# A change to a kernel

A Trainium2 kernel in raw Bass. Each change is traced through the code before it is run; then its result is given, and at the end why.

## The kernel

This version passes the check below. Parts that the changes do not touch are left out, as marked.

~~~python
from contextlib import ExitStack
import concourse.bass as bass
from concourse import mybir
F32 = mybir.dt.float32
I32 = mybir.dt.int32
ALU = mybir.AluOpType
ACT = mybir.ActivationFunctionType
X_AXIS = mybir.AxisListType.X
P = 128
LN_EPS = 1e-5
L2_EPS = 1e-12
QK_SCALE = 10.0
MASKED = -1.0e30
RSQRT_MAGIC = float(0x5F3759DF)
NORM_LINKS = 14
def ds(start, size):
    return bass.ds(start, size)
class Link:
    def __init__(self, engine, sem, base):
        self.engine, self.sem, self.base, self.n = engine, sem, base, 0
    def __call__(self, instruction):
        self.n += 1
        instruction.then_inc(self.sem, 1)
        self.engine.wait_ge(self.sem, self.base + self.n)
def sandwich_kernel(nc, x, w_qkv, w_out, ln_g, ln_b, Wq, Wk, Wv, q_scale, k_scale, Wo, gate_w, gate_b,
                    w1, b1, w2, b2, out):
    NB, S, E = x.shape
    ST = S // P
    NT = NB * ST
    H1 = 16
    D1 = E // H1
    H2, _, D2 = q_scale.shape
    NP = H2 * D2 // P
    NE, _, FF = w1.shape
    FC = FF // P
    assert E == P and ST == 2 and D2 * 2 == P and H2 == 2 * NP
    CT = 4
    NCH = NT // CT
    CW = CT * P
    ctx = ExitStack()
    with ctx:
        def sb(name, shape, dt=F32):
            return ctx.enter_context(nc.sbuf_tensor(name, shape, dt))
        def sem(name):
            return ctx.enter_context(nc.semaphore(name))
        bank = [ctx.enter_context(nc.psum_tensor(f"bank{i}", [P, 512], F32)) for i in range(8)]
        xres = sb("xres", [P, NT * P])
        hTres = sb("hTres", [P, NT * P])
# ... lines 49 to 51 left out
        wout_sb = sb("wout_sb", [P, E])
# ... lines 53 to 67 left out
        ident = sb("ident", [P, P])
        headmask = sb("headmask", [P, H1])
# ... lines 70 to 73 left out
        mv = sb("mv", [P, CT, 2])
        pad = sb("pad", [P, 64])
        bst3 = sb("bst3", [P, 3, ST, 6])
        mv3 = sb("mv3", [P, 3, ST, 2])
        rstd3 = sb("rstd3", [P, 3, ST])
        epsln = sb("epsln", [P, 1])
# ... lines 80 to 84 left out
        xh = sb("xh", [P, ST, P])
        xT = sb("xT", [P, S])
        qT = sb("qT", [P, S])
        kT = sb("kT", [P, S])
        kz = sb("kz", [P, H1, S])
        vaug = sb("vaug", [P, ST, H1, D1 + 1])
        nmax = sb("nmax", [P, 4, ST])
        prob = sb("prob", [P, 3, ST, S])
        probT = sb("probT", [P, 2, ST, S])
        rsum = sb("rsum", [P, ST, H1])
        onat = sb("onat", [P, ST, P])
        oT = sb("oT", [P, S])
        tmp = sb("tmp", [P, CT, P])
# ... lines 98 to 117 left out
        hid = sb("hid", [P, 2, FC, CW])
# ... lines 119 to 121 left out
        s_x, s_wa, s_wb, s_wc, s_vec, s_out = (sem(n) for n in ("s_x", "s_wa", "s_wb", "s_wc", "s_vec", "s_out"))
        s_vz, s_const, s_zero, s_vcol_ps, s_vcols, s_spread, s_nat_ps, s_nat = (
            sem(n) for n in ("s_vz", "s_const", "s_zero", "s_vcol_ps", "s_vcols", "s_spread", "s_nat_ps", "s_nat"))
        s_cst1 = sem("s_cst1")
        s_link = sem("s_link")
        a_xh, a_xT_ps, a_xT, a_qk_ps, a_v_ps, a_qT, a_kT, a_kz, a_v = (
            sem("a_" + n) for n in ("xh", "xT_ps", "xT", "qk_ps", "v_ps", "qT", "kT", "kz", "v"))
        a_s, a_nmax, a_exp, a_t, a_pT, a_pv, a_onat, a_oT_ps, a_oT, a_y, a_ydone, a_link = (
            sem("a_" + n) for n in ("s", "nmax", "exp", "t", "pT", "pv", "onat", "oT_ps", "oT", "y", "ydone", "link"))
# ... lines 131 to 134 left out
        b_mv, b_lnv, b_rstd = ([sem(f"b_{n}{i}") for i in range(3)] for n in ("mv", "lnv", "rstd"))
# ... lines 136 to 139 left out
        XQ = 4
# ... lines 141 to 170 left out
        def _(pool):
# ... lines 172 to 176 left out
            nc.gpsimd.memset(eps12[:, :], L2_EPS).then_inc(s_const, 1)
            nc.gpsimd.memset(epsln[:, :], LN_EPS).then_inc(s_const, 1)
            pool.wait_ge(s_cst1, 3)
            nc.gpsimd.affine_select(out=ident[:, :], in_=ident[:, :], compare_op=ALU.not_equal, fill=1.0,
                                    base=0, pattern=[[-1, P]], channel_multiplier=1).then_inc(s_const, 1)
            nc.gpsimd.affine_select(out=headmask[:, :], in_=headmask[:, :], compare_op=ALU.is_ge, fill=0.0,
                                    base=0, pattern=[[-D1, H1]], channel_multiplier=1).then_inc(s_cst1, 1)
            pool.wait_ge(s_cst1, 4)
            nc.gpsimd.affine_select(out=headmask[:, :], in_=headmask[:, :], compare_op=ALU.is_ge, fill=0.0,
                                    base=D1 - 1, pattern=[[D1, H1]], channel_multiplier=-1).then_inc(s_const, 1)
            nc.gpsimd.affine_select(out=causal[:, 1, :], in_=causal[:, 1, :], compare_op=ALU.is_ge, fill=MASKED,
                                    base=0, pattern=[[-1, P]], channel_multiplier=1).then_inc(s_const, 1)
            pool.wait_ge(s_const, 7)
            HG = 4
            def mask_keys(b):
                pool.wait_ge(a_kT, b + 1)
                for j in range(H1 // HG):
                    nc.gpsimd.tensor_tensor(
                        kz[:, HG * j:HG * (j + 1), :],
                        kT[:, :].unsqueeze(1).broadcast_to([P, HG, S]),
                        headmask[:, HG * j:HG * (j + 1)].unsqueeze(2).broadcast_to([P, HG, S]),
                        ALU.mult).then_inc(a_kz, 1)
            with pool.Fori(0, NB) as b:
                mask_keys(b)
            def b_normalize(b, p):
                pool.wait_ge(b_rec, b * NP + (p + 1))
                for t in range(2):
                    pr = prob2[:, (2 * p + t) % 4, :].rearrange("q (n s) -> q n s", n=3)
                    nc.gpsimd.tensor_tensor(pr, pr, rblk[:, p % 2, t, :].unsqueeze(2).broadcast_to([P, 3, P]),
                                            ALU.mult).then_inc(b_pn, 1)
            def b_keep_input(b):
                pool.wait_ge(b_h2T, b + 1)
                nc.gpsimd.tensor_copy(hTres[:, ds(b * S, S)], h2T[:, :]).then_inc(b_res, 1)
            for p in range(NP):
                b_normalize(0, p)
# ... lines 212 to 218 left out
        def carry_wait():
            carried[0] += 1
            nc.vector.memset(pad[:, carried[0] % 64:carried[0] % 64 + 1], 0.0)
        def rsqrt_steps(link, n, var, eps):
            v, t, i, a, y = (q[:, 0:n] for q in (rs_v, rs_t, rs_i, rs_a, rs_y))
            link(nc.vector.tensor_scalar_add(v, var, eps))
            link(nc.vector.tensor_single_scalar(t, v.bitcast(I32), 1, ALU.arith_shift_right))
            link(nc.vector.tensor_scalar(i, t, -1.0, RSQRT_MAGIC, ALU.mult, ALU.add))
            guess = i.bitcast(F32)
            for step in range(3):
                yy = guess if step == 0 else y
                link(nc.vector.tensor_tensor(a, yy, yy, ALU.mult))
                link(nc.vector.scalar_tensor_tensor(a, a, -0.5, v, ALU.mult, ALU.mult))
                link(nc.vector.scalar_tensor_tensor(y, a, 1.5, yy, ALU.add, ALU.mult))
        def norm_stats(link, tiles):
            n = len(tiles)
            for i, tile in enumerate(tiles):
                last = nc.vector.bn_stats(bst[:, i, :], tile)
            link(last)
            carry_wait()
            for i in range(n):
                last = nc.vector.bn_aggr(mv[:, i, :], bst[:, i, :])
            link(last)
            rsqrt_steps(link, n, mv[:, 0:n, 1], LN_EPS)
        def normalize(dst, src, i):
            return nc.vector.tensor_scalar(dst, src, mv[:, i, 0:1], rs_y[:, i:i + 1], ALU.subtract, ALU.mult)
        SB, TB = bank[0:3], bank[3:5]
        QK, VX, OB = bank[5], bank[6], bank[7]
        O1 = OB[:, 0:ST * H1 * (D1 + 1)].rearrange("p (i h d) -> p i h d", i=ST, h=H1)
        S2, T2 = bank[0:2], bank[3:5]
        QK2, N2, OV2, Y2 = bank[5], bank[6], bank[7], bank[2]
        HB, EB = bank[0:4], bank[4:6]
        BLOCKS = ((0, 0), (1, 0), (1, 1))
        @block.tensor
        def _(pe):
            pe.sem_inc(c_e, 1)
            pe.wait_ge(s_const, 7)
            pe.wait_ge(s_vec, 16 * 6)
            nc.tensor.transpose(bank[0][:, 0:P], vrows[:, :], ident[:, :]).then_inc(s_vcol_ps, 1)
            pe.wait_ge(s_spread, 1)
            for i in range(3):
# ... lines 260 to 263 left out
            def a_turn_x(b):
                pe.wait_ge(a_xh, b + 1)
                for i in range(ST):
                    last = nc.tensor.transpose(VX[:, (ST + i) * P:(ST + i + 1) * P], xh[:, i, :], ident[:, :])
                last.then_inc(a_xT_ps, 1)
            def a_project(b):
                pe.wait_ge(a_xT, b + 1)
                nc.tensor.matmul(QK[:, 0:S], wqkv_sb[:, 0:E], xT[:, :], start=True, stop=True)
                nc.tensor.matmul(QK[:, S:2 * S], wqkv_sb[:, E:2 * E], xT[:, :], start=True, stop=True).then_inc(a_qk_ps, 1)
                for i in range(ST):
                    last = nc.tensor.matmul(VX[:, i * P:(i + 1) * P], xT[:, i * P:(i + 1) * P],
                                            wqkv_sb[:, 2 * E:3 * E], start=True, stop=True)
                last.then_inc(a_v_ps, 1)
            def a_batch(b, last_batch):
                pe.wait_ge(a_qT, b + 1)
                for k in range(H1 + 3):
                    if k < H1:
                        if k % 4 == 0:
                            pe.wait_ge(a_kz, b * 4 + (k // 4 + 1))
                        if k >= 3:
                            pe.wait_ge(a_exp, b * H1 + (k - 2))
                        for i in range(ST):
                            last = nc.tensor.matmul(SB[k % 3][:, i * S:(i + 1) * S], qT[:, i * P:(i + 1) * P],
                                                    kz[:, k, :], start=True, stop=True)
                        last.then_inc(a_s, 1)
                    h = k - 2
                    if 0 <= h < H1:
                        pe.wait_ge(a_exp, b * H1 + (h + 1))
                        if h == 1:
                            pe.wait_ge(a_ydone, b + 1)
                        for j in range(ST):
                            for i in range(ST):
                                last = nc.tensor.transpose(TB[h % 2][:, j * S + i * P:j * S + (i + 1) * P],
                                                           prob[:, h % 3, i, j * P:(j + 1) * P], ident[:, :])
                        last.then_inc(a_t, 1)
                    h = k - 3
                    if 0 <= h:
                        if h == 0:
                            pe.wait_ge(a_v, b + 1)
                        pe.wait_ge(a_pT, b * H1 + (h + 1))
                        for i in range(ST):
                            for j in range(ST):
                                last = nc.tensor.matmul(O1[:, i, h, :], probT[:, h % 2, j, i * P:(i + 1) * P],
                                                        vaug[:, j, h, :], start=(j == 0), stop=(j == ST - 1))
                        last.then_inc(a_pv, 1)
                if not last_batch:
                    a_turn_x(b + 1)
                pe.wait_ge(a_onat, b + 1)
                for i in range(ST):
                    last = nc.tensor.transpose(TB[0][:, i * P:(i + 1) * P], onat[:, i, :], ident[:, :])
                last.then_inc(a_oT_ps, 1)
                if not last_batch:
                    a_project(b + 1)
                pe.wait_ge(a_oT, b + 1)
                for i in range(ST):
                    last = nc.tensor.matmul(TB[1][:, i * P:(i + 1) * P], oT[:, i * P:(i + 1) * P], wout_sb[:, :],
                                            start=True, stop=True)
                last.then_inc(a_y, 1)
            a_turn_x(0)
            a_project(0)
            with pe.Fori(0, NB - 1) as b:
                a_batch(b, False)
            a_batch(NB - 1, True)
            pe.wait_ge(s_wb, 16 * 6)
            def b_turn_x(b, start):
                pe.wait_ge(b_xh, b + 1)
                if not start:
                    pe.wait_ge(b_ln, b * NP)
                for i in range(ST):
                    last = nc.tensor.transpose(N2[:, i * P:(i + 1) * P], xh[:, i, :], ident[:, :])
                last.then_inc(b_hT_ps, 1)
            def b_project_qk(b, p):
                if p == 0:
                    pe.wait_ge(b_hT, b + 1)
                pe.wait_ge(b_k, b * NP + p)
                w = slice(p * P, (p + 1) * P)
                nc.tensor.matmul(QK2[:, 0:S], wq_sb[:, w], hT[:, :], start=True, stop=True)
                nc.tensor.matmul(QK2[:, S:2 * S], wk_sb[:, w], hT[:, :], start=True, stop=True).then_inc(b_qk_ps, 1)
            def b_project_v(b, p, early):
                if not early:
                    pe.wait_ge(b_oT, b * NP + (p - 3))
                for i in range(ST):
                    last = nc.tensor.matmul(OV2[:, S + i * P:S + (i + 1) * P], hT[:, i * P:(i + 1) * P],
                                            wv_sb[:, p * P:(p + 1) * P], start=True, stop=True)
                last.then_inc(b_v_ps, 1)
            def b_norms(b, p):
                pe.wait_ge(b_sq, b * NP + (p + 1))
                nc.tensor.matmul(N2[:, :], blockones[:, :], sq[:, :, :].rearrange("p a s -> p (a s)"),
                                 start=True, stop=True).then_inc(b_n_ps, 1)
            def b_scores(b, p, t, first):
                h = 2 * p + t
                if h >= 2 or not first:
                    pe.wait_ge(b_m, b * H2 + (h - 1))
                nc.tensor.matmul(S2[t][:, 0:P], qTs[:, p % 2, 0:P], kpair[:, p % 2, t, 0:P], start=True, stop=True)
                nc.tensor.matmul(S2[t][:, P:3 * P], qTs[:, p % 2, P:2 * P], kpair[:, p % 2, t, :],
                                 start=True, stop=True).then_inc(b_s, 1)
            def b_turn_probs(b, p, first):
                for t in range(2):
                    h = 2 * p + t
                    pe.wait_ge(b_pn, b * H2 + (h + 1))
                    if t == 0 and not first:
                        pe.wait_ge(b_pT, b * H2 + h)
                    for n in range(3):
                        last = nc.tensor.transpose(T2[t][:, n * P:(n + 1) * P], prob2[:, h % 4, n * P:(n + 1) * P],
                                                   ident[:, :])
                    last.then_inc(b_t, 1)
            def b_values(b, p, first):
                if not first:
                    pe.wait_ge(b_oT, b * NP + p)
                pe.wait_ge(b_pT, b * H2 + 2 * (p + 1))
                for j in range(ST):
                    for t in range(2):
                        last = nc.tensor.matmul(OV2[t * D2:(t + 1) * D2, j * P:S], vpair[:, p % 4, j, t * D2:(t + 1) * D2],
                                                prob2T[:, p % 2, t, 2 * j * P:(2 + j) * P], start=(j == 0), stop=(j == 1))
                last.then_inc(b_pv, 1)
            YN = Y2[:, 0:S]
# ... lines 380 to 410 left out
            def back(b, p, n):
                return (b, p - n) if p >= n else (b - 1, p - n + NP)
# ... lines 413 to 455 left out
            def c_up(ch, e):
                for c in range(FC):
                    if e >= 1:
                        pe.wait_ge(c_hid, ch * (NE * FC) + ((e - 1) * FC + c + 1))
                    nc.tensor.matmul(HB[c][:, :], w1_sb[:, e, c * P:(c + 1) * P], hTres[:, ds(ch * CW, CW)],
                                     start=True, stop=True).then_inc(c_h, 1)
# ... lines 462 to 479 left out
        def _(act):
            act.sem_inc(b_gbs, 1)
            nc.scalar.preload_act_table_set("natural_log_exp_and_others")
            def a_load_batch(b):
                act.wait_ge(a_xT_ps, b + 1)
                nc.scalar.copy(xT[:, :], VX[:, S:2 * S]).then_inc(a_xT, 1)
            def a_load_qk(b):
                act.wait_ge(a_qk_ps, b + 1)
                nc.scalar.copy(kT[:, :], QK[:, S:2 * S]).then_inc(a_kT, 1)
                nc.scalar.mul(qT[:, :], QK[:, 0:S], float(D1) ** -0.5).then_inc(a_qT, 1)
            def a_batch(b, last_batch):
                for k in range(H1):
                    act.wait_ge(a_nmax, b * H1 + (k + 1))
                    if k >= 3:
                        act.wait_ge(a_t, b * H1 + (k - 2))
                    for i in range(ST):
                        last = nc.scalar.activation(prob[:, k % 3, i, :], SB[k % 3][:, i * S:(i + 1) * S], ACT.Exp,
                                                    bias=nmax[:, k % 4, i:i + 1], scale=1.0)
                    last.then_inc(a_exp, 1)
                if not last_batch:
                    a_load_batch(b + 1)
                act.wait_ge(a_oT_ps, b + 1)
                nc.scalar.copy(oT[:, :], TB[0][:, 0:S]).then_inc(a_oT, 1)
                if not last_batch:
                    a_load_qk(b + 1)
            a_load_batch(0)
            a_load_qk(0)
            with act.Fori(0, NB - 1) as b:
                a_batch(b, False)
            a_batch(NB - 1, True)
            def b_turned_x(b):
                act.wait_ge(b_hT_ps, b + 1)
                nc.scalar.activation(hT[:, :], N2[:, 0:S], ACT.Identity, bias=vcols[:, R_B:R_B + 1],
                                     scale=vcols[:, R_G:R_G + 1]).then_inc(b_hT, 1)
            def b_out(b, p, first):
                if p == 0 and not first:
                    act.wait_ge(b_y, b)
                act.wait_ge(b_pv, b * NP + (p + 1))
                nc.scalar.copy(oT2[:, p, :], OV2[:, 0:S]).then_inc(b_oT, 1)
            def b_squares(b, p):
                act.wait_ge(b_qk_ps, b * NP + (p + 1))
                nc.scalar.activation(sq[:, :, :], QK2[:, :].rearrange("p (a s) -> p a s", a=2), ACT.Square).then_inc(b_sq, 1)
            def b_norms(b, p):
                act.wait_ge(b_v_ps, b * NP + (p + 1))
                nc.scalar.copy(vpair[:, p % 4, :, :], OV2[:, S:2 * S].rearrange("p (j d) -> p j d", j=ST)).then_inc(b_v, 1)
                act.wait_ge(b_n_ps, b * NP + (p + 1))
                norm = rr[:, :, :].rearrange("p a s -> p (a s)")
                nc.scalar.activation(norm, N2[:, :], ACT.Ln, bias=eps12[:, :], scale=1.0).then_inc(b_ln, 1)
                act.wait_ge(b_ln, b * NP + (p + 1))
                nc.scalar.activation(norm, norm, ACT.Exp, scale=-0.5).then_inc(b_rr, 1)
            def b_exp_pair(b, p):
                for t in range(2):
                    h = 2 * p + t
                    act.wait_ge(b_m, b * H2 + (h + 1))
                    nc.scalar.activation(prob2[:, h % 4, 0:P], smask[:, h % 4, 0:P], ACT.Exp,
                                         bias=nmax2[:, h % 4, 0:1], scale=-1.0, accum_out=sums[:, p % 2, t, 0:1])
                    nc.scalar.activation(prob2[:, h % 4, P:3 * P], smask[:, h % 4, P:3 * P], ACT.Exp,
                                         bias=nmax2[:, h % 4, 1:2], scale=-1.0, accum_out=sums[:, p % 2, t, 1:2]
                                         ).then_inc(b_exp, 1)
            def b_rsqrt(which, n):
                act.wait_ge(b_mv[which], n)
                r = rstd3[:, which, :]
                nc.scalar.activation(r, mv3[:, which, :, 1], ACT.Ln, bias=epsln[:, :], scale=1.0).then_inc(b_lnv[which], 1)
                act.wait_ge(b_lnv[which], n)
                nc.scalar.activation(r, r, ACT.Exp, scale=-0.5).then_inc(b_rstd[which], 1)
# ... lines 545 to 556 left out
            def b_epilogue_mid(b, step):
                if step == 3:
                    b_rsqrt(2, b + 1)
                if step == 5:
                    act.wait_ge(b_glog, b + 1)
                    nc.scalar.activation(gnorm[:, :, :], glog[:, :, :], ACT.Exp).then_inc(b_gexp, 1)
# ... lines 563 to 596 left out
            with act.Fori(0, NCH) as ch:
                for e in range(NE):
                    for c in range(FC):
                        act.wait_ge(c_h, ch * (NE * FC) + (e * FC + c + 1))
                        if c == 0:
                            act.wait_ge(c_e, ch * NE + max(e, 1))
                        nc.scalar.activation(hid[:, e % 2, c, :], HB[c][:, :], ACT.Gelu_apprx_tanh,
                                             bias=vcols[:, R_B1 + e * FC + c:R_B1 + e * FC + c + 1],
                                             scale=1.0).then_inc(c_hid, 1)
        @block.vector
        def _(dve):
# ... lines 608 to 610 left out
            nc.vector.memset(vaug[:, :, :, D1:D1 + 1], 1.0)
            nc.vector.memset(blockones[:, :], 0.0)
            link0(nc.vector.memset(kpair[:, :, :, :], 0.0))
            nc.vector.memset(blockones[0:D2, 0:D2], 1.0).then_inc(s_const, 1)
            nc.vector.memset(blockones[D2:P, D2:P], 1.0).then_inc(s_const, 1)
            dve.wait_ge(s_vcol_ps, 1)
            link0(nc.vector.tensor_copy(vcols[:, :], bank[0][:, 0:P]))
# ... lines 618 to 625 left out
            nc.vector.tensor_copy(gbnat[:, 0:1], gbnat[:, 0:1]).then_inc(s_nat, 1)
            def x_tile(b, i):
                return xres[:, ds((b * ST + i) * P, P)]
            def a_norm_x(b, link):
                norm_stats(link, [x_tile(b, i) for i in range(ST)])
                for i in range(ST):
                    last = normalize(xh[:, i, :], x_tile(b, i), i)
                last.then_inc(a_xh, 1)
            def a_values(b):
                dve.wait_ge(a_v_ps, b + 1)
                nc.vector.tensor_copy(vaug[:, :, :, 0:D1], VX[:, 0:S].rearrange("p (i h d) -> p i h d", i=ST, h=H1)
                                      ).then_inc(a_v, 1)
            def a_turned(b, h):
                dve.wait_ge(a_t, b * H1 + (h + 1))
                if h >= 2:
                    dve.wait_ge(a_pv, b * H1 + (h - 1))
                nc.vector.tensor_copy(probT[:, h % 2, :, :], TB[h % 2][:, :].rearrange("p (j s) -> p j s", j=ST)
                                      ).then_inc(a_pT, 1)
            def a_batch(b, link, last_batch):
                for k in range(H1 + 2):
                    if k < H1:
                        dve.wait_ge(a_s, b * H1 + (k + 1))
                        nc.vector.tensor_reduce(nmax[:, k % 4, :], SB[k % 3][:, :].rearrange("p (i t) -> p i t", i=ST),
                                                X_AXIS, ALU.max, negate=True).then_inc(a_nmax, 1)
                    if k == 1:
                        a_values(b)
                    if k >= 2:
                        a_turned(b, k - 2)
                    if k == 8 and not last_batch:
                        a_norm_x(b + 1, link)
                dve.wait_ge(a_pv, b * H1 + H1)
                link(nc.vector.reciprocal(rsum[:, :, :], O1[:, :, :, D1]))
                nc.vector.tensor_tensor(onat[:, :, :].rearrange("p i (h d) -> p i h d", h=H1), O1[:, :, :, 0:D1],
                                        rsum[:, :, :].unsqueeze(3).broadcast_to([P, ST, H1, D1]), ALU.mult
                                        ).then_inc(a_onat, 1)
                dve.wait_ge(a_y, b + 1)
                norm_stats(link, [TB[1][:, i * P:(i + 1) * P] for i in range(ST)])
                for i in range(ST):
                    last = normalize(tmp[:, i, :], TB[1][:, i * P:(i + 1) * P], i)
                link(last)
                for i in range(ST):
                    last = nc.vector.tensor_tensor(x_tile(b, i), x_tile(b, i), tmp[:, i, :], ALU.add)
                last.then_inc(a_ydone, 1)
            for i in range(XQ):
                dve.wait_ge(s_x, 16 * XQ)
            a_norm_x(0, link0)
            A_LINKS = 2 * NORM_LINKS + 2
            with dve.Fori(0, NB - 1) as b:
                link = Link(dve, a_link, b * A_LINKS)
                a_batch(b, link, False)
                assert link.n == A_LINKS, link.n
            link = Link(dve, a_link, (NB - 1) * A_LINKS)
            a_batch(NB - 1, link, True)
            dve.wait_ge(a_ydone, NB + 1)
            def b_stats(which, tiles, link):
                for i, tile in enumerate(tiles):
                    last = nc.vector.bn_stats(bst3[:, which, i, :], tile)
                link(last)
                carry_wait()
                for i in range(ST):
                    last = nc.vector.bn_aggr(mv3[:, which, i, :], bst3[:, which, i, :])
                last.then_inc(b_mv[which], 1)
            def b_norm(which, n, dst, src):
                dve.wait_ge(b_rstd[which], n)
                for i in range(ST):
                    last = nc.vector.tensor_scalar(dst[i], src[i], mv3[:, which, i, 0:1], rstd3[:, which, i:i + 1],
                                                   ALU.subtract, ALU.mult)
                return last
            xt = [tmp[:, i, :] for i in range(ST)]
            def b_norm_x(b, step, link):
                if step == 0:
                    b_stats(0, [x_tile(b, i) for i in range(ST)], link)
                if step == 1:
                    link(b_norm(0, b + 1, xt, [x_tile(b, i) for i in range(ST)]))
                if step == 2:
                    b_stats(1, xt, link)
                if step == 3:
                    b_norm(1, b + 1, [xh[:, i, :] for i in range(ST)], xt).then_inc(b_xh, 1)
            def b_normalize_qk(b, p):
                dve.wait_ge(b_rr, b * NP + (p + 1))
                nc.vector.scalar_tensor_tensor(qTs[:, p % 2, :], QK2[:, 0:S], qks[:, p:p + 1], rr[:, 0, :], ALU.mult, ALU.mult)
                for t in range(2):
                    r = slice(t * D2, (t + 1) * D2)
                    last = nc.vector.tensor_tensor(kpair[r, p % 2, t, :], QK2[r, S:2 * S], rr[r, 1, :], ALU.mult)
                last.then_inc(b_k, 1)
            def b_maxes(b, p, t):
                h = 2 * p + t
                dve.wait_ge(b_s, b * H2 + (h + 1))
                carry_wait()
                nc.vector.tensor_tensor_reduce(
                    out=smask[:, h % 4, 0:P], in0=S2[t][:, 0:P], in1=causal[:, 1, :],
                    scale=-1.0, scalar=3.0e38, op0=ALU.add, op1=ALU.min, accum_out=nmax2[:, h % 4, 0:1])
                nc.vector.tensor_tensor_reduce(
                    out=smask[:, h % 4, P:3 * P], in0=S2[t][:, P:3 * P], in1=causal[:, :, :].rearrange("p a s -> p (a s)"),
                    scale=-1.0, scalar=3.0e38, op0=ALU.add, op1=ALU.min, accum_out=nmax2[:, h % 4, 1:2]).then_inc(b_m, 1)
            def b_sums(b, p):
                dve.wait_ge(b_exp, b * H2 + 2 * (p + 1))
                nc.vector.reciprocal(rblk[:, p % 2, :, 0:2], sums[:, p % 2, :, :])
                nc.vector.reciprocal(rblk[:, p % 2, :, 2:3], sums[:, p % 2, :, 1:2]).then_inc(b_rec, 1)
            def b_turned(b, p):
                for t in range(2):
                    dve.wait_ge(b_t, b * H2 + (2 * p + t + 1))
                    nc.vector.tensor_copy(prob2T[:, p % 2, t, :], T2[t][:, 0:3 * P]).then_inc(b_pT, 1)
# ... lines 729 to 776 left out
            B_LINKS = n_first + 1 + 5
# ... lines 778 to 818 left out
            C_LINKS = 2 * NORM_LINKS + 5
# ... lines 820 to 826 left out
_INS = ['L0_attn_x', 'L0_attn_w_qkv', 'L0_attn_w_out', 'L0_ffn_ln_g', 'L0_ffn_ln_b', 'L0_ffn_Wq', 'L0_ffn_Wk', 'L0_ffn_Wv',
        'L0_ffn_q_scale', 'L0_ffn_k_scale', 'L0_ffn_Wo', 'L0_ffn_gate_w', 'L0_ffn_gate_b', 'L0_ffn_w1', 'L0_ffn_b1',
        'L0_ffn_w2', 'L0_ffn_b2']
def kernel(**inputs):
# ... lines 831 to 836 left out
    for name in _INS:
        a = _np.ascontiguousarray(inputs[name])
        arrays[f"in_{name}"] = a
        args.append(nc.dram_tensor(f"in_{name}", a.shape, _mybir.dt.from_np(a.dtype), kind="ExternalInput").ap())
    shape = inputs['L0_attn_x'].shape
    args.append(nc.dram_tensor("out_0", shape, _mybir.dt.float32, kind="ExternalOutput").ap())
# ... lines 843 to 846 left out
~~~

## The check

Each version is built for the chip and then run in the instruction-level simulator with its race detector on. The run must end, and the outputs must be finite and agree with the reference within bounds. A version can fail by a data race, a semaphore race, a deadlock, NaN or inf, wrong values, a read of memory that it has not written, or a refusal by the build. The simulator fills memory that was never written with NaN and refuses most reads of bytes that still belong to an earlier tile.

## Change 1, to the kernel above

~~~diff
--- before.py
+++ after.py
@@ -86,12 +86,16 @@
         xT = sb("xT", [P, S])
         qT = sb("qT", [P, S])
         kT = sb("kT", [P, S])
-        kz = sb("kz", [P, H1, S])
-        vaug = sb("vaug", [P, ST, H1, D1 + 1])
+        kz_hid = sb("kz_hid", [P, H1 * S])
+        kz = kz_hid[:, :].rearrange("p (h s) -> p h s", h=H1)
+        GH = 4
+        VW = P // GH
+        vaug = sb("vaug", [P, ST, H1, VW])
         nmax = sb("nmax", [P, 4, ST])
-        prob = sb("prob", [P, 3, ST, S])
-        probT = sb("probT", [P, 2, ST, S])
-        rsum = sb("rsum", [P, ST, H1])
+        prob = sb("prob", [P, 4, ST, S])
+        probT = hTres[:, :].rearrange("p (h j s) -> p h j s", h=2 * GH, j=ST)
+        og = sb("og", [P, S])
+        rsum = sb("rsum", [P, ST, GH])
         onat = sb("onat", [P, ST, P])
         oT = sb("oT", [P, S])
         tmp = sb("tmp", [P, CT, P])
@@ -115,7 +119,7 @@
         gsm = sb("gsm", [P, ST])
         gnorm = sb("gnorm", [P, ST, NE])
         gT = sb("gT", [NE, S])
-        hid = sb("hid", [P, 2, FC, CW])
+        hid = kz_hid[:, :].rearrange("p (a c t) -> p a c t", a=2, c=FC)
         acc = sb("acc", [P, CT, P])
         gch = sb("gch", [P, CT, NE])
         fin = sb("fin", [P, 2, CT, P])
@@ -126,8 +130,9 @@
         s_link = sem("s_link")
         a_xh, a_xT_ps, a_xT, a_qk_ps, a_v_ps, a_qT, a_kT, a_kz, a_v = (
             sem("a_" + n) for n in ("xh", "xT_ps", "xT", "qk_ps", "v_ps", "qT", "kT", "kz", "v"))
-        a_s, a_nmax, a_exp, a_t, a_pT, a_pv, a_onat, a_oT_ps, a_oT, a_y, a_ydone, a_link = (
-            sem("a_" + n) for n in ("s", "nmax", "exp", "t", "pT", "pv", "onat", "oT_ps", "oT", "y", "ydone", "link"))
+        a_s, a_nmax, a_exp, a_t, a_pT, a_pv, a_og, a_on_ps, a_onat, a_oT_ps, a_oT, a_y, a_ydone, a_link = (
+            sem("a_" + n) for n in ("s", "nmax", "exp", "t", "pT", "pv", "og", "on_ps", "onat", "oT_ps", "oT", "y", "ydone", "link"))
+        a_mv, a_lnv, a_rstd = ({i: sem(f"a_{n}{i}") for i in (0, 2)} for n in ("mv", "lnv", "rstd"))
         b_xh, b_hT_ps, b_hT, b_qk_ps, b_sq, b_n_ps, b_ln, b_rr, b_k, b_v_ps, b_v = (
             sem("b_" + n) for n in ("xh", "hT_ps", "hT", "qk_ps", "sq", "n_ps", "ln", "rr", "k", "v_ps", "v"))
         b_s, b_m, b_exp, b_rec, b_pn, b_t, b_pT, b_pv, b_oT, b_y, b_link = (
@@ -187,17 +192,19 @@
             nc.gpsimd.affine_select(out=causal[:, 1, :], in_=causal[:, 1, :], compare_op=ALU.is_ge, fill=MASKED,
                                     base=0, pattern=[[-1, P]], channel_multiplier=1).then_inc(s_const, 1)
             pool.wait_ge(s_const, 7)
-            HG = 4
-            def mask_keys(b):
+            def mask_keys(b, first):
                 pool.wait_ge(a_kT, b + 1)
-                for j in range(H1 // HG):
+                for j in range(H1 // GH):
+                    if not first:
+                        pool.wait_ge(a_s, (b - 1) * H1 + GH * (j + 1))
                     nc.gpsimd.tensor_tensor(
-                        kz[:, HG * j:HG * (j + 1), :],
-                        kT[:, :].unsqueeze(1).broadcast_to([P, HG, S]),
-                        headmask[:, HG * j:HG * (j + 1)].unsqueeze(2).broadcast_to([P, HG, S]),
+                        kz[:, GH * j:GH * (j + 1), :],
+                        kT[:, :].unsqueeze(1).broadcast_to([P, GH, S]),
+                        headmask[:, GH * j:GH * (j + 1)].unsqueeze(2).broadcast_to([P, GH, S]),
                         ALU.mult).then_inc(a_kz, 1)
-            with pool.Fori(0, NB) as b:
-                mask_keys(b)
+            mask_keys(0, True)
+            with pool.Fori(1, NB) as b:
+                mask_keys(b, False)
             def b_normalize(b, p):
                 pool.wait_ge(b_rec, b * NP + (p + 1))
                 for t in range(2):
@@ -244,7 +251,9 @@
             return nc.vector.tensor_scalar(dst, src, mv[:, i, 0:1], rs_y[:, i:i + 1], ALU.subtract, ALU.mult)
         SB, TB = bank[0:3], bank[3:5]
         QK, VX, OB = bank[5], bank[6], bank[7]
-        O1 = OB[:, 0:ST * H1 * (D1 + 1)].rearrange("p (i h d) -> p i h d", i=ST, h=H1)
+        OG, ON = OB[:, 0:S], OB[:, S:2 * S]
+        YT, Y1 = QK[:, 0:S], QK[:, S:2 * S]
+        NG = H1 // GH
         S2, T2 = bank[0:2], bank[3:5]
         QK2, N2, OV2, Y2 = bank[5], bank[6], bank[7], bank[2]
         HB, EB = bank[0:4], bank[4:6]
@@ -274,56 +283,94 @@
                     last = nc.tensor.matmul(VX[:, i * P:(i + 1) * P], xT[:, i * P:(i + 1) * P],
                                             wqkv_sb[:, 2 * E:3 * E], start=True, stop=True)
                 last.then_inc(a_v_ps, 1)
-            def a_batch(b, last_batch):
-                pe.wait_ge(a_qT, b + 1)
-                for k in range(H1 + 3):
-                    if k < H1:
-                        if k % 4 == 0:
-                            pe.wait_ge(a_kz, b * 4 + (k // 4 + 1))
-                        if k >= 3:
-                            pe.wait_ge(a_exp, b * H1 + (k - 2))
-                        for i in range(ST):
-                            last = nc.tensor.matmul(SB[k % 3][:, i * S:(i + 1) * S], qT[:, i * P:(i + 1) * P],
-                                                    kz[:, k, :], start=True, stop=True)
-                        last.then_inc(a_s, 1)
-                    h = k - 2
-                    if 0 <= h < H1:
-                        pe.wait_ge(a_exp, b * H1 + (h + 1))
-                        if h == 1:
-                            pe.wait_ge(a_ydone, b + 1)
-                        for j in range(ST):
-                            for i in range(ST):
-                                last = nc.tensor.transpose(TB[h % 2][:, j * S + i * P:j * S + (i + 1) * P],
-                                                           prob[:, h % 3, i, j * P:(j + 1) * P], ident[:, :])
-                        last.then_inc(a_t, 1)
-                    h = k - 3
-                    if 0 <= h:
-                        if h == 0:
-                            pe.wait_ge(a_v, b + 1)
-                        pe.wait_ge(a_pT, b * H1 + (h + 1))
-                        for i in range(ST):
-                            for j in range(ST):
-                                last = nc.tensor.matmul(O1[:, i, h, :], probT[:, h % 2, j, i * P:(i + 1) * P],
-                                                        vaug[:, j, h, :], start=(j == 0), stop=(j == ST - 1))
-                        last.then_inc(a_pv, 1)
-                if not last_batch:
-                    a_turn_x(b + 1)
-                pe.wait_ge(a_onat, b + 1)
+            def head_back(b, k, n, size=H1):
+                return (b, k - n) if k >= n else (b - 1, k - n + size)
+            def a_scores(b, k, first):
+                if k % GH == 0:
+                    pe.wait_ge(a_kz, b * (H1 // GH) + (k // GH + 1))
+                if k == 0 and not first:
+                    pe.wait_ge(a_exp, b * H1)
+                elif k >= 3:
+                    pe.wait_ge(a_exp, b * H1 + (k - 2))
                 for i in range(ST):
-                    last = nc.tensor.transpose(TB[0][:, i * P:(i + 1) * P], onat[:, i, :], ident[:, :])
-                last.then_inc(a_oT_ps, 1)
-                if not last_batch:
-                    a_project(b + 1)
-                pe.wait_ge(a_oT, b + 1)
+                    last = nc.tensor.matmul(SB[k % 3][:, i * S:(i + 1) * S], qT[:, i * P:(i + 1) * P],
+                                            kz[:, k, :], start=True, stop=True)
+                last.then_inc(a_s, 1)
+            def a_turn_probs(b, h, first):
+                pe.wait_ge(a_exp, b * H1 + (h + 1))
+                if h >= 2 or not first:
+                    pe.wait_ge(a_pT, b * H1 + (h - 1))
+                for j in range(ST):
+                    for i in range(ST):
+                        last = nc.tensor.transpose(TB[h % 2][:, j * S + i * P:j * S + (i + 1) * P],
+                                                   prob[:, h % 4, i, j * P:(j + 1) * P], ident[:, :])
+                last.then_inc(a_t, 1)
+            def a_values(b, g, first):
+                if g == 0:
+                    pe.wait_ge(a_v, b + 1)
+                if g >= 1 or not first:
+                    pe.wait_ge(a_onat, b * NG + g)
+                pe.wait_ge(a_pT, b * H1 + (g + 1) * GH)
+                for j in range(ST):
+                    for t in range(GH):
+                        h = g * GH + t
+                        last = nc.tensor.matmul(OG[t * VW:(t + 1) * VW, :], vaug[:, j, h, :], probT[:, h % (2 * GH), j, :],
+                                                start=(j == 0), stop=(j == ST - 1))
+                last.then_inc(a_pv, 1)
+            def a_turn_outputs(b, g):
+                pe.wait_ge(a_og, b * NG + (g + 1))
                 for i in range(ST):
-                    last = nc.tensor.matmul(TB[1][:, i * P:(i + 1) * P], oT[:, i * P:(i + 1) * P], wout_sb[:, :],
-                                            start=True, stop=True)
-                last.then_inc(a_y, 1)
+                    last = nc.tensor.transpose(ON[:, i * P:(i + 1) * P], og[:, i * P:(i + 1) * P], ident[:, :])
+                last.then_inc(a_on_ps, 1)
+            def a_epilogue(b, k):
+                if k == 5:
+                    pe.wait_ge(a_onat, (b + 1) * NG)
+                    for i in range(ST):
+                        last = nc.tensor.transpose(YT[:, i * P:(i + 1) * P], onat[:, i, :], ident[:, :])
+                    last.then_inc(a_oT_ps, 1)
+                if k == 6:
+                    pe.wait_ge(a_oT, b + 1)
+                    for i in range(ST):
+                        last = nc.tensor.matmul(Y1[:, i * P:(i + 1) * P], oT[:, i * P:(i + 1) * P], wout_sb[:, :],
+                                                start=True, stop=True)
+                    last.then_inc(a_y, 1)
+            def a_lagging(b, k, first):
+                if k % GH == 2 and (k > 2 or not first):
+                    a_values(*head_back(b, k // GH, 1, NG), first and k == 6)
+                if k % GH == 3 and (k > 3 or not first):
+                    a_turn_outputs(*head_back(b, k // GH, 1, NG))
+            def a_batch(b, first, last_batch):
+                if first:
+                    pe.wait_ge(a_qT, b + 1)
+                for k in range(H1):
+                    if k > 0 or first:
+                        a_scores(b, k, first)
+                    if k >= 2 or not first:
+                        a_turn_probs(*head_back(b, k, 2), first and k < 4)
+                    if k == 0 and not first:
+                        pe.wait_ge(a_qT, b + 1)
+                        a_scores(b, k, first)
+                    a_lagging(b, k, first)
+                    if not first:
+                        a_epilogue(b - 1, k)
+                    if not last_batch:
+                        if k == 9:
+                            a_turn_x(b + 1)
+                        if k == 11:
+                            if not first:
+                                pe.wait_ge(a_ydone, b + 1)
+                            a_project(b + 1)
             a_turn_x(0)
             a_project(0)
-            with pe.Fori(0, NB - 1) as b:
-                a_batch(b, False)
-            a_batch(NB - 1, True)
+            a_batch(0, True, False)
+            with pe.Fori(1, NB - 1) as b:
+                a_batch(b, False, False)
+            a_batch(NB - 1, False, True)
+            for k in range(7):
+                if k < 2:
+                    a_turn_probs(NB - 1, H1 - 2 + k, False)
+                a_lagging(NB, k, False)
+                a_epilogue(NB - 1, k)
             pe.wait_ge(s_wb, 16 * 6)
             def b_turn_x(b, start):
                 pe.wait_ge(b_xh, b + 1)
@@ -483,30 +530,66 @@
             def a_load_batch(b):
                 act.wait_ge(a_xT_ps, b + 1)
                 nc.scalar.copy(xT[:, :], VX[:, S:2 * S]).then_inc(a_xT, 1)
-            def a_load_qk(b):
+            def a_load_k(b):
                 act.wait_ge(a_qk_ps, b + 1)
-                nc.scalar.copy(kT[:, :], QK[:, S:2 * S]).then_inc(a_kT, 1)
+                if isinstance(b, int) and b == 0:
+                    nc.scalar.copy(kT[:, :], QK[:, S:2 * S]).then_inc(a_kT, 1)
+                else:
+                    act.wait_ge(a_kz, b * (H1 // GH))
+                    nc.scalar.copy(kT[:, :], QK[:, S:2 * S]).then_inc(a_kT, 1)
+            def a_load_q(b):
                 nc.scalar.mul(qT[:, :], QK[:, 0:S], float(D1) ** -0.5).then_inc(a_qT, 1)
-            def a_batch(b, last_batch):
+            def a_rsqrt(which, n):
+                act.wait_ge(a_mv[which], n)
+                r = rstd3[:, which, :]
+                nc.scalar.activation(r, mv3[:, which, :, 1], ACT.Ln, bias=epsln[:, :], scale=1.0).then_inc(a_lnv[which], 1)
+                act.wait_ge(a_lnv[which], n)
+                nc.scalar.activation(r, r, ACT.Exp, scale=-0.5).then_inc(a_rstd[which], 1)
+            def a_group_output(n):
+                act.wait_ge(a_pv, n)
+                nc.scalar.copy(og[:, :], OG).then_inc(a_og, 1)
+            def a_epilogue(b, k):
+                if k == 6:
+                    act.wait_ge(a_oT_ps, b + 1)
+                    nc.scalar.copy(oT[:, :], YT).then_inc(a_oT, 1)
+                if k == 8:
+                    a_rsqrt(2, b + 1)
+            def a_batch(b, first, last_batch):
                 for k in range(H1):
+                    if not first:
+                        a_epilogue(b - 1, k)
+                    if k % GH == 3 and (k > 3 or not first):
+                        a_group_output(b * NG + k // GH)
+                    if not last_batch:
+                        if k == 5:
+                            a_rsqrt(0, b + 2)
+                        if k == 10:
+                            a_load_batch(b + 1)
+                        if k == 12:
+                            a_load_k(b + 1)
+                        if k == H1 - 1:
+                            act.wait_ge(a_s, (b + 1) * H1)
+                            a_load_q(b + 1)
                     act.wait_ge(a_nmax, b * H1 + (k + 1))
-                    if k >= 3:
-                        act.wait_ge(a_t, b * H1 + (k - 2))
+                    if k >= 4 or not first:
+                        act.wait_ge(a_t, b * H1 + (k - 3))
                     for i in range(ST):
-                        last = nc.scalar.activation(prob[:, k % 3, i, :], SB[k % 3][:, i * S:(i + 1) * S], ACT.Exp,
+                        last = nc.scalar.activation(prob[:, k % 4, i, :], SB[k % 3][:, i * S:(i + 1) * S], ACT.Exp,
                                                     bias=nmax[:, k % 4, i:i + 1], scale=1.0)
                     last.then_inc(a_exp, 1)
-                if not last_batch:
-                    a_load_batch(b + 1)
-                act.wait_ge(a_oT_ps, b + 1)
-                nc.scalar.copy(oT[:, :], TB[0][:, 0:S]).then_inc(a_oT, 1)
-                if not last_batch:
-                    a_load_qk(b + 1)
+            act.wait_ge(s_const, 7)
+            a_rsqrt(0, 1)
             a_load_batch(0)
-            a_load_qk(0)
-            with act.Fori(0, NB - 1) as b:
-                a_batch(b, False)
-            a_batch(NB - 1, True)
+            a_load_k(0)
+            a_load_q(0)
+            a_batch(0, True, False)
+            with act.Fori(1, NB - 1) as b:
+                a_batch(b, False, False)
+            a_batch(NB - 1, False, True)
+            for k in range(9):
+                if k == 3:
+                    a_group_output(NB * NG)
+                a_epilogue(NB - 1, k)
             def b_turned_x(b):
                 act.wait_ge(b_hT_ps, b + 1)
                 nc.scalar.activation(hT[:, :], N2[:, 0:S], ACT.Identity, bias=vcols[:, R_B:R_B + 1],
@@ -608,6 +691,7 @@
             link0 = Link(dve, s_link, 0)
             for credit in (a_ydone, c_acc, c_fin):
                 dve.sem_inc(credit, 1)
+            link0(nc.vector.memset(vaug[:, :, :, :], 0.0))
             nc.vector.memset(vaug[:, :, :, D1:D1 + 1], 1.0)
             nc.vector.memset(blockones[:, :], 0.0)
             link0(nc.vector.memset(kpair[:, :, :, :], 0.0))
@@ -626,72 +710,95 @@
             nc.vector.tensor_copy(gbnat[:, 0:1], gbnat[:, 0:1]).then_inc(s_nat, 1)
             def x_tile(b, i):
                 return xres[:, ds((b * ST + i) * P, P)]
-            def a_norm_x(b, link):
-                norm_stats(link, [x_tile(b, i) for i in range(ST)])
-                for i in range(ST):
-                    last = normalize(xh[:, i, :], x_tile(b, i), i)
-                last.then_inc(a_xh, 1)
-            def a_values(b):
-                dve.wait_ge(a_v_ps, b + 1)
-                nc.vector.tensor_copy(vaug[:, :, :, 0:D1], VX[:, 0:S].rearrange("p (i h d) -> p i h d", i=ST, h=H1)
-                                      ).then_inc(a_v, 1)
-            def a_turned(b, h):
-                dve.wait_ge(a_t, b * H1 + (h + 1))
-                if h >= 2:
-                    dve.wait_ge(a_pv, b * H1 + (h - 1))
-                nc.vector.tensor_copy(probT[:, h % 2, :, :], TB[h % 2][:, :].rearrange("p (j s) -> p j s", j=ST)
-                                      ).then_inc(a_pT, 1)
-            def a_batch(b, link, last_batch):
-                for k in range(H1 + 2):
-                    if k < H1:
-                        dve.wait_ge(a_s, b * H1 + (k + 1))
-                        nc.vector.tensor_reduce(nmax[:, k % 4, :], SB[k % 3][:, :].rearrange("p (i t) -> p i t", i=ST),
-                                                X_AXIS, ALU.max, negate=True).then_inc(a_nmax, 1)
-                    if k == 1:
-                        a_values(b)
-                    if k >= 2:
-                        a_turned(b, k - 2)
-                    if k == 8 and not last_batch:
-                        a_norm_x(b + 1, link)
-                dve.wait_ge(a_pv, b * H1 + H1)
-                link(nc.vector.reciprocal(rsum[:, :, :], O1[:, :, :, D1]))
-                nc.vector.tensor_tensor(onat[:, :, :].rearrange("p i (h d) -> p i h d", h=H1), O1[:, :, :, 0:D1],
-                                        rsum[:, :, :].unsqueeze(3).broadcast_to([P, ST, H1, D1]), ALU.mult
-                                        ).then_inc(a_onat, 1)
-                dve.wait_ge(a_y, b + 1)
-                norm_stats(link, [TB[1][:, i * P:(i + 1) * P] for i in range(ST)])
-                for i in range(ST):
-                    last = normalize(tmp[:, i, :], TB[1][:, i * P:(i + 1) * P], i)
-                link(last)
-                for i in range(ST):
-                    last = nc.vector.tensor_tensor(x_tile(b, i), x_tile(b, i), tmp[:, i, :], ALU.add)
-                last.then_inc(a_ydone, 1)
-            for i in range(XQ):
-                dve.wait_ge(s_x, 16 * XQ)
-            a_norm_x(0, link0)
-            A_LINKS = 2 * NORM_LINKS + 2
-            with dve.Fori(0, NB - 1) as b:
-                link = Link(dve, a_link, b * A_LINKS)
-                a_batch(b, link, False)
-                assert link.n == A_LINKS, link.n
-            link = Link(dve, a_link, (NB - 1) * A_LINKS)
-            a_batch(NB - 1, link, True)
-            dve.wait_ge(a_ydone, NB + 1)
-            def b_stats(which, tiles, link):
+            def stats(which, tiles, link, mv_sem):
                 for i, tile in enumerate(tiles):
                     last = nc.vector.bn_stats(bst3[:, which, i, :], tile)
                 link(last)
                 carry_wait()
                 for i in range(ST):
                     last = nc.vector.bn_aggr(mv3[:, which, i, :], bst3[:, which, i, :])
-                last.then_inc(b_mv[which], 1)
-            def b_norm(which, n, dst, src):
-                dve.wait_ge(b_rstd[which], n)
+                last.then_inc(mv_sem[which], 1)
+            def norm(which, n, dst, src, rstd_sem):
+                dve.wait_ge(rstd_sem[which], n)
                 for i in range(ST):
                     last = nc.vector.tensor_scalar(dst[i], src[i], mv3[:, which, i, 0:1], rstd3[:, which, i:i + 1],
                                                    ALU.subtract, ALU.mult)
                 return last
             xt = [tmp[:, i, :] for i in range(ST)]
+            y_tiles = [Y1[:, i * P:(i + 1) * P] for i in range(ST)]
+            def a_norm_x(b, step, link):
+                if step == 0:
+                    stats(0, [x_tile(b, i) for i in range(ST)], link, a_mv)
+                else:
+                    norm(0, b + 1, [xh[:, i, :] for i in range(ST)], [x_tile(b, i) for i in range(ST)], a_rstd
+                         ).then_inc(a_xh, 1)
+            def a_values(b, first):
+                dve.wait_ge(a_v_ps, b + 1)
+                if not first:
+                    dve.wait_ge(a_pv, b * NG)
+                nc.vector.tensor_copy(vaug[:, :, :, 0:D1], VX[:, 0:S].rearrange("p (i h d) -> p i h d", i=ST, h=H1)
+                                      ).then_inc(a_v, 1)
+            def a_turned(b, h):
+                dve.wait_ge(a_t, b * H1 + (h + 1))
+                nc.vector.tensor_copy(probT[:, h % (2 * GH), :, :], TB[h % 2][:, :].rearrange("p (j s) -> p j s", j=ST)
+                                      ).then_inc(a_pT, 1)
+            def a_divide(b, g, link):
+                dve.wait_ge(a_on_ps, b * NG + (g + 1))
+                o = ON.rearrange("p (i t c) -> p i t c", i=ST, t=GH)
+                link(nc.vector.reciprocal(rsum[:, :, :], o[:, :, :, D1]))
+                dst = onat[:, :, g * GH * D1:(g + 1) * GH * D1].rearrange("p i (t d) -> p i t d", t=GH)
+                nc.vector.tensor_tensor(dst, o[:, :, :, 0:D1], rsum[:, :, :].unsqueeze(3).broadcast_to([P, ST, GH, D1]),
+                                        ALU.mult).then_inc(a_onat, 1)
+            def a_epilogue(b, k, link):
+                if k == 7:
+                    dve.wait_ge(a_y, b + 1)
+                    stats(2, y_tiles, link, a_mv)
+                if k == 9:
+                    link(norm(2, b + 1, xt, y_tiles, a_rstd))
+                    for i in range(ST):
+                        last = nc.vector.tensor_tensor(x_tile(b, i), x_tile(b, i), xt[i], ALU.add)
+                    last.then_inc(a_ydone, 1)
+            def a_batch(b, link, first, last_batch):
+                for k in range(H1):
+                    dve.wait_ge(a_s, b * H1 + (k + 1))
+                    nc.vector.tensor_reduce(nmax[:, k % 4, :], SB[k % 3][:, :].rearrange("p (i t) -> p i t", i=ST),
+                                            X_AXIS, ALU.max, negate=True).then_inc(a_nmax, 1)
+                    if k >= 2 or not first:
+                        a_turned(*((b, k - 2) if k >= 2 else (b - 1, k - 2 + H1)))
+                    if k % GH == 0 and (k > 4 or not first):
+                        a_divide(*((b, k // GH - 2) if k > 4 else (b - 1, k // GH - 2 + NG)), link)
+                    if k == 3:
+                        a_values(b, first)
+                    if not first:
+                        a_epilogue(b - 1, k, link)
+                    if not last_batch:
+                        if k in (5, 7):
+                            a_norm_x(b + 1, 0 if k == 5 else 1, link)
+            for i in range(XQ):
+                dve.wait_ge(s_x, 16 * XQ)
+            a_norm_x(0, 0, link0)
+            a_norm_x(0, 1, link0)
+            link = Link(dve, a_link, 0)
+            a_batch(0, link, True, False)
+            n_a0 = link.n
+            A_LINKS = 1 + NG + 2
+            with dve.Fori(1, NB - 1) as b:
+                link = Link(dve, a_link, (b - 1) * A_LINKS + n_a0)
+                a_batch(b, link, False, False)
+                assert link.n == A_LINKS, link.n
+            link = Link(dve, a_link, (NB - 2) * A_LINKS + n_a0)
+            a_batch(NB - 1, link, False, True)
+            for k in range(10):
+                if k < 2:
+                    a_turned(NB - 1, H1 - 2 + k)
+                if k in (0, 4):
+                    a_divide(NB - 1, NG - 2 + k // GH, link)
+                a_epilogue(NB - 1, k, link)
+            dve.wait_ge(a_ydone, NB + 1)
+            def b_stats(which, tiles, link):
+                stats(which, tiles, link, b_mv)
+            def b_norm(which, n, dst, src):
+                return norm(which, n, dst, src, b_rstd)
             def b_norm_x(b, step, link):
                 if step == 0:
                     b_stats(0, [x_tile(b, i) for i in range(ST)], link)
~~~

### Trace

1. Hunks in order.
- Buffers: `kz` becomes a view of `kz_hid`, which `hid` also views. `vaug` widens to VW = 32, `prob` goes to 4 slots, and `probT` becomes an 8-slot view of `hTres`. `og` is new and `rsum` shrinks.
- Semaphores: `a_og`, `a_on_ps` and `a_mv/a_lnv/a_rstd` for 0 and 2 are new.
- Pool: `mask_keys` waits on `a_s`; batch 0 is peeled off.
- PSUM: OG and ON share bank 7; YT and Y1 share bank 5.
- PE: batches are pipelined across the boundary by `head_back`, `a_lagging` and `a_epilogue`, with a tail `for k in range(7)`.
- ACT: Ln/Exp rsqrt, `a_group_output`, separate and earlier loads of k and q, and a tail of 9.
- DVE: zero memset of `vaug`, grouped divide, generic `stats/norm`, new link counts, and a tail of 10.

2. Do the views fit? HB has four banks, so FC = 4 and `hid` needs 2*4*512 = 4096 columns, equal to `kz` at 16*256. `probT` needs 8*2*256 = 4096 columns of `hTres`, which means NT = 32 and NB = 16. The input shape is not printed, so this stays an assumption. Phases B and C write `hTres` and `hid` only after waits on later PE work (`b_h2T`, `c_h`), which follows the last PE reads of `probT` and `kz`. The Trainium skill's TensorE page says matmuls complete in program order.

3. Is the OG matmul legal? lhsT `vaug[:, j, h, :]` is [128,32], rhs is [128,256], and the output is partitions 32t to 32t+31 of bank 7. For j=0, the four t values each use `start` in a different quadrant; j=1 accumulates. The Trainium skill's PSUM page says start clears bits only over the bank times the quadrants written, so the four open groups do not clear one another. `vaug` is fully zeroed under `link0`, then column 8 is set to 1.0 and columns 0 to 7 are copied. All 128 OG rows are therefore defined when ACT copies them.

4. Bank 7 among three engines. PE writes OG and incs `a_pv`; ACT copies and incs `a_og`; PE transposes into ON and incs `a_on_ps`; DVE divides and incs `a_onat`. The next `a_values` waits `a_onat >= b*NG+g`. Every handover is guarded. In the ON view, c = 256/(2*4) = 32 and element D1 is the sum; `onat` columns g*32 onward keep head order.

5. Bank 5. `a_project(b+1)` at k=11 waits `a_ydone >= b+1`. The credit of 1 plus b epilogues meets it after DVE k=9. YT is written at k=5, after `a_qT >= b+1` at k=0, so ACT has finished with QK. Y1 at k=6 follows `a_oT`, so ACT's read of YT is over.

6. Slots.
- Scores k=0 wait `a_exp >= b*16`, which frees banks 0, 1 and 2 for k=0..2. From k=3 the wait is k-2.
- `prob[k%4]` waits `a_t >= b*16+k-3`, so head k-4 is turned.
- TB[h%2] waits `a_pT >= b*16+h-1`, so head h-2 is copied.
- `a_turned` lost its `a_pv` wait. Slot h%8 was last read by group h//4-2. For h=8 that group is 0, issued on PE at k=6, while the transpose of head 8 is at k=10. In-order PE completion makes `a_t` cover it.
- `nmax[k%4]` was read by exp k-4, which is covered through `a_s`.

7. Pool: kz group j for batch b waits `a_s >= (b-1)*16+4(j+1)`, so its reads are over. kT is rewritten only after `a_kz >= 4(b+1)`. qT is rewritten after `a_s >= 16(b+1)`. `vaug` is rewritten at DVE k=3 after `a_pv >= 4b`, which PE supplies at its k=2.

8. Link counts. A middle batch has divides at k=0,4,8,12 (4), epilogue stats and norm (2), and stats for x (1): 7 = 1+NG+2. Batch 0 has divides at 8 and 12 plus stats: 3. The bases (b-1)*7+3 follow on exactly.

9. Steady-state progress.
- DVE k=5 stats feed ACT k=5 rsqrt, which feeds DVE k=7 norm, PE k=9 turn, ACT k=10 copy and PE k=11 project.
- PE k=3 `a_turn_outputs` of (b-1,3) needs ACT k=3 with `a_pv >= 4b`, given at PE k=2; DVE k=4 divides and PE k=5 reads `onat`.
- PE k=6 waits `a_oT`, given at ACT k=6, which needs only PE k=5. DVE k=7 needs `a_y` from PE k=6; ACT k=8 needs `a_mv[2]`.

No cycle appears in the loop. The initial `act.wait_ge(s_const, 7)` is met by five Pool and two DVE increments.

10. The PE tail, by hand with NB = 16: `for k in range(7)` calls `a_lagging(NB, k, False)` and then `a_epilogue(NB - 1, k)`.
- k=0,1: turns heads 14 and 15 of batch 15. Lagging does nothing.
- k=2: `head_back(16, 0, 1, 4)` gives (15, 3), the last group, as needed.
- k=3: `a_turn_outputs(15, 3)`, as needed.
- k=5: YT transposes; onat reaches 64 through the DVE tail at k=4.
- k=6: 6 % 4 == 2 and `not first` is true. `head_back(16, 1, 1, 4)` has 1 >= 1, so it returns (16, 0), a group of a batch that does not exist.

Does anything stop that call? `a_lagging` has no bound on b. `a_values(16, 0, False)` begins with `if g == 0: pe.wait_ge(a_v, b + 1)`, a wait for 17.

11. Who increments `a_v`? Only DVE's `a_values(b, first)`, at k=3 of each `a_batch`: once in batch 0, NB-2 times in the loop, once in the last batch, so 16 in all. The DVE tail calls `a_turned`, `a_divide` and `a_epilogue`, never `a_values`. Phase B uses `b_v`. The count stays at 16 and PE waits for 17.

12. Could the rest get round it? In PE's tail, `a_epilogue(15, 6)` comes after `a_lagging`, so Y1 and `a_y` = 16 are never issued. DVE tail k=7 stands at `dve.wait_ge(a_y, 16)`; ACT tail k=8 stands at `a_mv[2] >= 16`. PE, DVE and ACT are all stopped, and phase B never begins. ACT's tail calls `a_group_output` only at k=3 and DVE's divides only at k=0 and 4, so no engine expects an extra group.

13. Weighing. The extra `a_values(NB, 0)` is unconditional on every schedule and for every NB. The parts before it are ordered by the waits traced above. The unseen shape behind the `probT` view could at most cause an earlier build refusal. The forecast is a hang in the PE tail at k=6, on `a_v >= NB+1`.

Verdict before the run: it deadlocks (chance of passing: 3 in 100).

### Result

The version deadlocked.

~~~text
DeadlockException: Deadlock detected!
simulate(): machine quiescent with 31 timeline(s) still parked — deadlock:
  core 0 I-160: parked on SemWait { wait: SyncWait { sync_type: semaphore, id: 159, ant_name: Some("b_rec"), wait_mode: sem_ge_imm, wait_value: Some(1), wait_reg: None }, receive_overhead_ns: 35 }
  core 0 I-2503: parked on SemWait { wait: SyncWait { sync_type: semaphore, id: 140, ant_name: Some("a_mv2"), wait_mode: sem_ge_imm, wait_value: Some(16), wait_reg: None }, receive_overhead_ns: 8 }
[cut]
~~~

## Trying a fix

Steps 10 to 12 already found it. Of the printed lines, `a_mv2` at 16 is the ACT tail's wait and `b_rec` at 1 is Pool's first in phase B. The PE wait on `a_v` is not visible, since the message is cut.

~~~diff
--- before.py
+++ after.py
@@ -370,5 +370,6 @@
                 if k < 2:
                     a_turn_probs(NB - 1, H1 - 2 + k, False)
-                a_lagging(NB, k, False)
+                if k < GH:
+                    a_lagging(NB, k, False)
                 a_epilogue(NB - 1, k)
             pe.wait_ge(s_wb, 16 * 6)
~~~

With GH = 4, the PE tail still issues `a_values(NB - 1, 3)` at k=2 and its output transpose at k=3, and drops only the call for batch NB. Then `a_y` and `a_mv2` reach 16 and phase B can start. No count elsewhere changes. The risk is a fault so far hidden behind the hang, in the reuse of `hTres` or `kz_hid` or in lines left out; the printed waits appear to order both. Chance of passing: 88 in 100.

The patched version passed the check.

The pass confirms that the surplus call in PE's drain was the only fault the check finds. The guard cures it: it removes a wait that nothing could meet, adds no order and gives up no overlap or part of the change. A bound inside `a_lagging` would have served as well. The patched version was not run on a chip. The try's remark on the reuse of `hTres` and `kz_hid` rests partly on left-out lines.

## Why change 1 failed

The rule comes from the code: a wait for more than all the increments of its semaphore is never met. Before the change, PE's `a_batch` finished its own batch and waited on `a_v` only for the batch it was given, so no drain could name batch NB. A chip would hang too (not run), as the Trainium skill's page on debugging hangs lists unsatisfiable semaphore waits as a cause.

The trace in hindsight. The forecast was right. Steps 10 to 12 decided it, and they hold: the tail run by hand to k=6, the 16 increments of `a_v` against a wait for 17, and the chain through `a_y` to ACT. Step 2 rested on an assumed NB = 16, because the input shape is not printed; the value 16 on `a_mv2` settles it. The build also accepted the `probT` and `hid` views, which closes the doubt left in step 13. Step 2's remark on phases B and C leaned partly on left-out lines and did not carry the verdict; the patched version keeps those views and passes.

To carry over. When a loop is software-pipelined and its drain reuses the steady-state helper with batch index NB, run the drain for every k and check that each modulo condition fires only for work that exists. Compare each wait there with the total number of increments of its semaphore.
